# A change to a kernel

A Trainium2 kernel in raw Bass. Each change is traced through the code before it is run; then its result is given, and at the end why.

## The inputs

From the reference program:

~~~python
kernel_name = 'mk_conv_preact_d2_conv_nchw256_4965d5'
~~~

The reference program's inputs, by name, type and shape:

~~~text
x: float32 [8, 256, 56, 56]
L0_conv_dw_off_w: float32 [256, 1, 7, 7]
L0_conv_dw_off_b: float32 [256]
L0_conv_pw_off_w: float32 [18, 256, 1, 1]
L0_conv_pw_off_b: float32 [18]
L0_conv_dw_msk_w: float32 [256, 1, 7, 7]
L0_conv_dw_msk_b: float32 [256]
L0_conv_pw_msk_w: float32 [9, 256, 1, 1]
L0_conv_pw_msk_b: float32 [9]
L0_conv_weight: float32 [256, 256, 3, 3]
L0_conv_bias: float32 [256]
L1_conv_conv_w: float32 [256, 1024]
L1_conv_gamma: float32 [256]
L1_conv_beta: float32 [256]
~~~

## The kernel

This version passes the check below. Parts that the changes do not touch are left out, as marked.

~~~python
from contextlib import ExitStack
import concourse.bass as bass
from concourse import mybir
F32 = mybir.dt.float32
I32 = mybir.dt.int32
U32 = mybir.dt.uint32
ALU = mybir.AluOpType
ACT = mybir.ActivationFunctionType
B, C, H, W = 8, 256, 56, 56
P = 128
CH = C // P
HW = H * W
ROWS = 8
NG = H // ROWS
GP = ROWS * W
TROWS = 2
NT = ROWS // TROWS
TP = TROWS * W
K = 9
NO = 3 * K
KS = 7
PAD = KS // 2
WP = W + 2 * PAD
ZS = 4
ZX = W + ZS - 1
ZW = ROWS * ZX
TS = H + 2
TE = -(-TS * TS // TP) * TP
GATHERS = K * NT
SLOTS = 9
SBUFS = 6
SPLIT = 5 * NT
UH = H // 2
UR = ROWS // 2
UP = UH + 2
UCOL = 128
Y_AT = (4, 5)
RING = NG + 1
EPS = 1e-5
PRIMED = 1
def build(nc, x, pw, pwb, dw, dwb, wdef, bias, wl1, gamma, beta, ident_in, sel_in, gavg_in, grid_in, out):
    tables = [nc.dram_tensor(f"table{i}", (TE, 4, C), F32, kind="Internal").ap() for i in range(2)]
    x1_d = nc.dram_tensor("x1_d", (B, C, HW), F32, kind="Internal").ap()
    y_d = nc.dram_tensor("y_d", (B, C, HW), F32, kind="Internal").ap()
# ... lines 45 to 48 left out
    with ExitStack() as ctx:
        def sb(name, shape, dt=F32):
            return ctx.enter_context(nc.sbuf_tensor(name, shape, dt))
        def sem(name):
            return ctx.enter_context(nc.semaphore(name))
# ... lines 54 to 82 left out
        wt_ring = sb("wt_ring", [TP, RING, 4, GATHERS])
        idx_a = sb("idx_a", [TP, NT, K], U32)
        idx_b = sb("idx_b", [TP, NT, K], U32)
        wts = sb("wts", [TP, 3, NT, K])
        wts0 = sb("wts0", [TP, NT, K])
        slots_all = sb("slots", [P, SLOTS, 4, C])
        slots = slots_all[0:TP]
        comb = sb("comb", [TP, SBUFS, C])
# ... lines 91 to 102 left out
        banks = [ctx.enter_context(nc.psum_tensor(f"bank{i}", [P, 512], F32)) for i in range(8)]
# ... lines 104 to 122 left out
        idx_ready = sem("idx_ready")
# ... lines 124 to 126 left out
        gathered = [sem(f"gathered{i}") for i in range(SLOTS)]
        wts_staged = sem("wts_staged")
        wts0_staged = sem("wts0_staged")
        product = sem("product")
        partial = sem("partial")
        combined = sem("combined")
        comb_read = sem("comb_read")
# ... lines 134 to 157 left out
        N_LOADS = 16
        SETUP_DVE = 7
        l1_tmp = slots_all[:, 0:6, :, :].rearrange("p s a c -> p (s a c)")
        zeros = slots_all[:, 6:9, :, :].rearrange("p s a c -> p (s a c)")
        dw_tmp = x1img[:, 0, 0:2 * CH * KS * KS].rearrange("p (f c k) -> p f c k", f=2, c=CH)
        pwb_tmp = x1img[0:TP, 0, 512:512 + NO]
        grid_tmp = x1img[0:TP, 1, 0:NG * NT * NO].rearrange("p (t o) -> p t o", o=NO)
        dwb_wide = x1img[:, 0, 1024:1024 + 2 * CH * TP].rearrange("p (f c n) -> p f c n", f=2, c=CH)
        bias_row = x1img[0:TP, 0, 2048:2048 + NO]
        def gather_no(n):
            return n // NT, n % NT
        def after_combined(g, n):
            return g * GATHERS + (SLOTS + n + 1)
        def schedule(eng, norm_image, second_image, step):
            norm_image(0)
            with eng.Fori(0, NG) as j:
                step(0, None, None, j, 0, None)
            norm_image(1)
            with eng.Fori(0, NG) as j:
                step(1, 0, None, j, 1, 0)
            with eng.Fori(0, (B - 2) // 2) as pair:
                for i in range(2):
                    b = pair * 2 + (i + 1)
                    norm_image(b + 1)
                    second_image(b - 1)
                    with eng.Fori(0, NG) as j:
                        step(b + 1, b, b - 1, j, i, 1 - i)
            second_image(B - 2)
            with eng.Fori(0, NG) as j:
                step(None, B - 1, B - 2, j, None, 1)
            second_image(B - 1)
            with eng.Fori(0, NG) as j:
                step(None, None, B - 1, j, None, None)
        block = ctx.enter_context(nc.Block())
        @block.sync
        def _(sp):
            sp.sem_inc(rows_free, PRIMED)
            sp.sem_inc(ybuf_free, 2)
            for dst, src in (
                (w_def[:], wdef),
                (w_l1[:, :, 0, :], wl1[0].rearrange("(m p) o -> p m o", p=P)),
                (pw_s[:], pw),
                (bias_s[:], bias),
# ... lines 201 to 212 left out
                sp.dma_start(l1_tmp[:, i * CH * C:(i + 1) * CH * C].rearrange("p (m o) -> p m o", m=CH),
                             wl1[1 + i].rearrange("(m p) o -> p m o", p=P)).then_inc(loaded, 16)
            sp.wait_ge(zero_src, 1)
            for table in tables:
                sp.dma_start(table.rearrange("(p n) s c -> p n (s c)", p=TP),
                             slots[:, SLOTS - 1:SLOTS].rearrange("p n s c -> p n (s c)")
                             .broadcast_to((TP, TE // TP, 4 * C))).then_inc(zeroed, 16)
            def norm_image(b):
                for c in range(CH):
                    sp.wait_ge(norm["n"]["done"], 2 * b + c + PRIMED)
                    sp.dma_start(raw[:, :], x_v[bass.ds(b, 1), :, c, :].rearrange("b p n -> p (b n)"))\
                        .then_inc(raw_loaded, 16)
            def step(fb, bb, lb, j, fp, bp):
                if bb is not None:
                    g = bb * NG + j
                    sp.wait_ge(x1_ready, g * 2 + PRIMED)
                    sp.sem_inc(sp_passed, 1)
                    sp.dma_start(xres[:], x_v[bass.ds(bb, 1), :, :, bass.ds(j * GP, GP)]
                                 .rearrange("b p m n -> p (b m) n")).then_inc(xres_loaded, 16)
                if lb is not None:
                    for m in range(CH):
                        sp.wait_ge(y_ready, lb * (CH * NG) + j * CH + (m + 1) + PRIMED)
                        sp.sem_inc(sp_passed, 1)
                        sp.dma_start(y_v[bass.ds(lb, 1), :, m, bass.ds(j * GP, GP)]
                                     .rearrange("b p n -> p (b n)"), ybuf[:, m, :]).then_inc(y_stored[m], 16)
                if fb is not None:
                    f = fb * NG + j
                    first_two = isinstance(fb, int)
                    sp.wait_ge(rows_copied, f * 4 + 4 + PRIMED)
                    sp.wait_ge(zeroed, 2 * 16)
                    if not first_two:
                        sp.wait_ge(combined, (fb - 1) * (NG * GATHERS) + SLOTS)
                    for dy in range(2):
                        for dx in range(2):
                            first = j * (ROWS * TS) + ((1 - dy) * TS + (1 - dx))
                            span = tables[fp][bass.ds(first, ROWS * TS), 2 * dy + dx, :]
                            sp.dma_start(span.rearrange("(r e) c -> e r c", e=TS)[0:W], rows_t[:])\
                                .then_inc(table_written[fp], 16)
                if bb is not None:
                    sp.wait_ge(x1_ready, g * 2 + 2 + PRIMED)
                    sp.sem_inc(sp_passed, 1)
                    sp.dma_start(x1_v[bass.ds(bb, 1), :, :, bass.ds(j * GP, GP)]
                                 .rearrange("b p m n -> p (b m) n"),
                                 x1img[:, :, bass.ds(j * GP, GP)]).then_inc(x1_stored, 16)
                if fb is not None:
                    sp.wait_ge(table_written[fp], fb // 2 * (NG * 64) + (j * 64 + 64))
                    sp.sem_inc(rows_free, 1)
                if lb is not None:
                    for m in range(CH):
                        sp.wait_ge(y_stored[m], lb * (NG * 16) + (j * 16 + 16))
                        sp.sem_inc(ybuf_free, 1)
            def second_image(b):
                pass
            schedule(sp, norm_image, second_image, step)
# ... lines 267 to 270 left out
            def load_half(b, m):
                sp.dma_start(xpad[:, m].rearrange("p h w -> p (h w)")[:, 0:HW],
                             y_v[bass.ds(b, 1), :, m, :].rearrange("b p n -> p (b n)")).then_inc(in_y[m], 16)
                sp.dma_start(x1img[:, m, 0:HW],
                             x1_v[bass.ds(b, 1), :, m, :].rearrange("b p n -> p (b n)")).then_inc(in_x1[m], 16)
            def store_half(b, m):
                sp.wait_ge(sum_done, b * CH + (m + 1))
                sp.dma_start(out_v[bass.ds(b, 1), :, m, :].rearrange("b p n -> p (b n)"),
                             x1img[:, m, 0:HW]).then_inc(out_stored[m], 16)
# ... lines 280 to 283 left out
                    store_half(b, m)
                for m in range(CH):
                    sp.wait_ge(out_stored[m], b * 16 + 16)
                    load_half(b + 1, m)
            for m in range(CH):
                store_half(B - 1, m)
            for m in range(CH):
                sp.wait_ge(out_stored[m], B * 16)
        @block.gpsimd
        def _(pool):
            def norm_image(b):
                pass
            def step(fb, bb, lb, j, fp, bp):
                if bb is None:
                    return
                g = bb * NG + j
                ring = g % RING
                pool.wait_ge(idx_ready, g + 1 + PRIMED)
                def stage_indices(buf, n_staged):
                    nc.gpsimd.tensor_copy(buf[:].rearrange("p t k -> p (t k)"),
                                          idx_ring[:, bass.ds(ring, 1), :].rearrange("p a n -> p (a n)"))\
                        .then_inc(idx_staged, 1)
                    pool.wait_ge(idx_staged, g * 2 + n_staged)
                stage_indices(idx_a, 1)
                pool.wait_ge(table_written[bp], bb // 2 * (NG * 64) + NG * 64)
                for n in range(GATHERS):
                    k, t = gather_no(n)
                    if n == SPLIT:
                        stage_indices(idx_b, 2)
                    buf = idx_a if n < SPLIT else idx_b
                    pool.wait_ge(combined, after_combined(g, n - SLOTS))
                    pool.sem_inc(slot_claimed, 1)
                    pool.indirect_dma_start(
                        slots[:, n % SLOTS, :, :].rearrange("p s c -> p (s c)"), None,
                        tables[bp].rearrange("e s c -> e (s c)"),
                        bass.IndirectOffsetOnAxis(ap=buf[:, t, k:k + 1], axis=0),
                    ).then_inc(gathered[n % SLOTS], 16)
            def second_image(b):
                pass
            pool.wait_ge(setup_dve, SETUP_DVE)
            pool.wait_ge(zeroed, 2 * 16)
            schedule(pool, norm_image, second_image, step)
        @block.vector
        def _(dve):
# ... lines 328 to 348 left out
            for f in range(2):
                for c in range(CH):
                    last = nc.vector.tensor_scalar(dwb_wide[:, f, c, :], dwb_wide[:, f, c, :],
                                                   dwb_s[:, f, c:c + 1], None, ALU.add)
            last.then_inc(setup_dve, 1)
            src = [l1_tmp[:, i * CH * C:(i + 1) * CH * C].rearrange("p (m o) -> p m o", m=CH) for i in range(3)]
            sums = l1_tmp[:, 3 * CH * C:5 * CH * C].rearrange("p (a m o) -> p a m o", a=2, m=CH)
# ... lines 356 to 361 left out
            nc.vector.tensor_tensor(w_l1[:, :, 3, :], sums[:, 1], src[0], ALU.subtract)
            nc.vector.tensor_tensor(w_l1[:, :, 4, :], sums[:, 1], src[0], ALU.add).then_inc(setup_dve, 1)
            dve.wait_ge(setup_dve, 4)
            for i, s in ((1, scale), (2, scale), (3, scale), (4, -scale)):
                last = nc.vector.tensor_scalar(w_l1[:, :, i, :], w_l1[:, :, i, :], s, None, ALU.mult)
            last.then_inc(setup_dve, 1)
            dve.wait_ge(setup_pe, 1)
            nc.vector.tensor_tensor(bias_row, off_ps[0:TP, 0:NO], pwb_tmp, ALU.add).then_inc(setup_dve, 1)
            dve.wait_ge(setup_dve, 6)
            nc.vector.tensor_tensor(base[:], grid_tmp,
                                    bias_row.rearrange("p (a o) -> p a o", a=1).broadcast_to((TP, NG * NT, NO)),
                                    ALU.add).then_inc(setup_dve, 1)
            dve.wait_ge(setup_dve, SETUP_DVE)
            def norm_chain(kind, stats, n):
                s, q = norm[kind], nrm[kind]
                dve.sem_inc(dve_passed, 1)
                nc.vector.bn_aggr(q[:, 0:2], stats).then_inc(s["dve"], 1)
                dve.wait_ge(s["dve"], n * 5 + 1)
                nc.vector.scalar_tensor_tensor(q[:, 1:2], q[:, 0:1], q[:, 0:1], q[:, 1:2],
                                               ALU.mult, ALU.add).then_inc(s["dve"], 1)
                dve.wait_ge(s["pe"], n + 1)
                nc.vector.tensor_copy(q[:, 2:4], stat_ps[kind]).then_inc(s["dve"], 1)
                dve.wait_ge(s["dve"], n * 5 + 3)
                nc.vector.scalar_tensor_tensor(q[:, 6:7], q[:, 2:3], q[:, 2:3], q[:, 3:4],
                                               ALU.mult, ALU.subtract).then_inc(s["dve"], 1)
                dve.wait_ge(s["std"], n + 1)
                nc.vector.reciprocal(q[:, 4:5], q[:, 7:8]).then_inc(s["dve"], 1)
                dve.wait_ge(s["dve"], n * 5 + 5)
                nc.vector.tensor_scalar(q[:, 5:6], q[:, 2:3], q[:, 4:5], -1.0,
                                        ALU.mult, ALU.mult).then_inc(s["ready"], 1)
            def norm_image(b):
                for c in range(CH):
                    dve.wait_ge(raw_loaded, b * 32 + 16 * (c + 1))
                    for i in range(NG):
                        last = nc.vector.bn_stats(st_n[:, i, :], raw[:, i * GP:(i + 1) * GP])
                    last.then_inc(x1_stats, 1)
                    dve.wait_ge(x1_stats, b * 2 + (c + 1))
                    if c == 0:
                        dve.wait_ge(norm["n"]["done"], 2 * b + PRIMED)
                    else:
                        dve.wait_ge(norm["n"]["done"], 2 * b + 1 + PRIMED)
                    norm_chain("n", st_n[:].rearrange("p a b -> p (a b)"), b * 2 + c)
            def indices_and_weights(fb, j):
                f = fb * NG + j
                steps = 11
                first = f * steps
                def after(i):
                    dve.wait_ge(front_dve, first + i)
                dve.wait_ge(off_ready, f + 1 + PRIMED)
                nc.vector.tensor_tensor(pos[:], off_ps[0:TP, 0:NT * NO].rearrange("p (t o) -> p t o", o=NO),
                                        base[:, bass.ds(j * NT, NT), :], ALU.add).then_inc(front_dve, 1)
                after(1)
                nc.vector.tensor_scalar(clamped[:], pos[:, :, 0:2 * K], -1.0, float(H), ALU.max, ALU.min)\
                    .then_inc(front_dve, 1)
                after(2)
                nc.vector.tensor_copy(cell_i[:], clamped[:]).then_inc(front_dve, 1)
                after(3)
                nc.vector.tensor_copy(cell_r[:], cell_i[:]).then_inc(front_dve, 1)
                after(4)
                nc.vector.tensor_tensor(above[:], cell_r[:], clamped[:], ALU.is_gt).then_inc(front_dve, 1)
                after(5)
                nc.vector.tensor_tensor(cell[:], cell_r[:], above[:], ALU.subtract).then_inc(front_dve, 1)
                after(6)
                nc.vector.tensor_tensor(frac[:], clamped[:], cell[:], ALU.subtract).then_inc(front_dve, 1)
                nc.vector.scalar_tensor_tensor(row_f[:], cell[:, :, 0:K], float(TS), cell[:, :, K:2 * K],
                                               ALU.mult, ALU.add).then_inc(front_dve, 1)
                after(8)
                nc.vector.tensor_scalar(frac0[:], frac[:], -1.0, 1.0, ALU.mult, ALU.add).then_inc(front_dve, 1)
                ring = f % RING
                nc.vector.tensor_scalar(
                    idx_ring[:, bass.ds(ring, 1), :].rearrange("p a (t k) -> p (a t) k", t=NT), row_f[:],
                    float(TS + 1), None, ALU.add)
                nc.vector.tensor_tensor(my[:, 1], frac[:, :, 0:K], pos[:, :, 2 * K:NO], ALU.mult)\
                    .then_inc(front_dve, 1)
                after(9)
                nc.vector.tensor_tensor(my[:, 0], frac0[:, :, 0:K], pos[:, :, 2 * K:NO], ALU.mult)\
                    .then_inc(front_dve, 1)
                after(11)
                for cy in range(2):
                    for cx in range(2):
                        dst = wt_ring[:, bass.ds(ring, 1), 2 * cy + cx, :].rearrange("p a (t k) -> p (a t) k", t=NT)
                        last = nc.vector.tensor_tensor(dst, my[:, cy], (frac if cx else frac0)[:, :, K:2 * K],
                                                       ALU.mult)
                last.then_inc(idx_ready, 1)
            def step(fb, bb, lb, j, fp, bp):
                if fb is not None and bb is None:
                    indices_and_weights(fb, j)
                if bb is None:
                    if lb is not None:
                        for m in range(CH):
                            second_layer(lb, j, m)
                    return
                g = bb * NG + j
                dve.wait_ge(idx_ready, g + 1 + PRIMED)
                nc.vector.tensor_copy(wts[:].rearrange("p s t k -> p (s t k)"),
                                      wt_ring[:, bass.ds(g % RING, 1), 1:4, :].rearrange("p a s n -> p (a s n)"))\
                    .then_inc(wts_staged, 1)
                dve.wait_ge(wts_staged, g + 1)
                for k in range(K):
                    for corner in range(1, 4):
                        for t in range(NT):
                            n = k * NT + t
                            if corner == 1:
                                dve.wait_ge(product, g * GATHERS + (n + 1))
                            else:
                                dve.wait_ge(partial, g * (2 * GATHERS) + (k * 2 * NT + (corner - 2) * NT + t + 1))
                            ins = nc.vector.scalar_tensor_tensor(
                                comb[:, n % SBUFS, :], slots[:, n % SLOTS, corner, :],
                                wts[:, corner - 1, t, k:k + 1], comb[:, n % SBUFS, :], ALU.mult, ALU.add)
                            ins.then_inc(combined if corner == 3 else partial, 1)
                    if lb is not None and k - 1 in Y_AT:
                        second_layer(lb, j, Y_AT.index(k - 1))
                if fb is not None:
                    indices_and_weights(fb, j)
                dve.wait_ge(tap_done, g * K + K + PRIMED)
                dve.wait_ge(xres_loaded, g * 16 + 16)
                for m in range(CH):
                    dst = x1img[:, m, bass.ds(j * GP, GP)]
                    nc.vector.scalar_tensor_tensor(dst, out_ps[m][:, 0:GP], bias_s[:, m:m + 1], xres[:, m, :],
                                                   ALU.add, ALU.add).then_inc(x1_ready, 1)
                for m in range(CH):
                    dve.wait_ge(x1_ready, g * 2 + (m + 1) + PRIMED)
                    nc.vector.bn_stats(st_m[:, m, bass.ds(j, 1), :].rearrange("p a b -> p (a b)"),
                                       x1img[:, m, bass.ds(j * GP, GP)]).then_inc(bn_chain, 1)
            def second_layer(lb, j, m):
                done = lb * (CH * NG * 3) + j * (CH * 3) + 3 * m
                dve.wait_ge(u_copied, lb * (4 * (NG + 1) + 1) + j * 4 + 9 + PRIMED)
                u = upad[:, m]
                v = vert[:].rearrange("p (r two) w -> p r two w", two=2)
                for odd in range(2):
                    ins = nc.vector.scalar_tensor_tensor(
                        v[:, :, odd, :], u[:, bass.ds(j * UR + 1, UR), :], 3.0,
                        u[:, bass.ds(j * UR + 2 * odd, UR), :], ALU.mult, ALU.add)
                ins.then_inc(y_chain, 1)
                dve.wait_ge(y_chain, done + 1)
                w = resized[:].rearrange("p r (c two) -> p r c two", two=2)
                for odd in range(2):
                    ins = nc.vector.scalar_tensor_tensor(
                        w[:, :, :, odd], vert[:, :, 1:1 + UH], 3.0,
                        vert[:, :, 2 * odd:2 * odd + UH], ALU.mult, ALU.add)
                ins.then_inc(y_chain, 1)
                dve.wait_ge(y_chain, done + 2)
                dve.wait_ge(y_mm, lb * (CH * NG) + j * CH + (m + 1))
                dve.wait_ge(ybuf_free, lb * (CH * NG) + j * CH + (m + 1))
                nc.vector.tensor_tensor(ybuf[:, m, :], y_ps[:, 0:GP],
                                        resized[:].rearrange("p r w -> p (r w)"), ALU.add)\
                    .then_inc(y_ready, 1)
                dve.wait_ge(y_ready, lb * (CH * NG) + j * CH + (m + 1) + PRIMED)
                nc.vector.bn_stats(st_y[:, m, bass.ds(lb * NG + j, 1), :].rearrange("p a b -> p (a b)"),
                                   ybuf[:, m, :]).then_inc(y_chain, 1)
            def second_image(b):
                dve.wait_ge(bn_chain, b * (NG * 2) + NG * 2)
                for m in range(CH):
                    dve.wait_ge(x1_normed, b * (2 * NG + 2) + PRIMED)
                    norm_chain(f"m{m}", st_m[:, m].rearrange("p a b -> p (a b)"), b)
            schedule(dve, norm_image, second_image, step)
            dve.wait_ge(y_chain, B * CH * NG * 3)
            for m in range(CH):
                nc.vector.bn_aggr(bn[:, m, 0:2], st_y[:, m].rearrange("p a b -> p (a b)")).then_inc(bn_std, 1)
            for m in range(CH):
                dve.wait_ge(bn_std, 2 * CH)
                nc.vector.reciprocal(bn[:, m, 3:4], bn[:, m, 2:3]).then_inc(bn_std, 1)
            for m in range(CH):
                dve.wait_ge(bn_std, 3 * CH)
                nc.vector.tensor_tensor(bn[:, m, 4:5], bn[:, m, 3:4], gamma_s[:, m:m + 1], ALU.mult)\
                    .then_inc(bn_std, 1)
            for m in range(CH):
                dve.wait_ge(bn_std, 4 * CH)
                nc.vector.tensor_tensor(bn[:, m, 5:6], bn[:, m, 0:1], bn[:, m, 4:5], ALU.mult).then_inc(bn_std, 1)
            for m in range(CH):
                dve.wait_ge(bn_std, 5 * CH)
# ... lines 533 to 542 left out
        def _(act):
            def std(kind, n):
                s, q = norm[kind], nrm[kind]
                act.wait_ge(s["dve"], n * 5 + 4)
                nc.scalar.activation(q[:, 7:8], q[:, 6:7], ACT.Sqrt, bias=eps_s[:, 0:1], scale=-1.0)\
                    .then_inc(s["std"], 1)
            def norm_image(b):
                for c in range(CH):
                    n = b * 2 + c
                    std("n", n)
                    act.wait_ge(norm["n"]["ready"], n + 1)
                    act.wait_ge(z_ready, b * NG + PRIMED)
                    nc.scalar.activation(xpad[:, c, PAD:PAD + H, PAD:PAD + W],
                                         raw[:].rearrange("p (h w) -> p h w", w=W), ACT.Identity,
                                         bias=nrm["n"][:, 5:6], scale=nrm["n"][:, 4:5])\
                        .then_inc(norm["n"]["done"], 1)
            def step(fb, bb, lb, j, fp, bp):
                f = None if fb is None else fb * NG + j
                def stage_rows():
                    act.wait_ge(norm["n"]["done"], fb * 2 + 2 + PRIMED)
                    act.wait_ge(rows_turned, f * 4 + PRIMED)
                    for c in range(CH):
                        nc.scalar.copy(stage[:, c], xpad[:, c, bass.ds(j * ROWS + PAD, ROWS), PAD:PAD + W])\
                            .then_inc(staged, 1)
                def copy_rows(q):
                    act.wait_ge(rows_turned, f * 4 + (q + 1) + PRIMED)
                    if q == 0:
                        act.wait_ge(rows_free, f + PRIMED)
                    nc.scalar.copy(rows_t[:, 2 * q:2 * q + 2, :],
                                   rows_ps[0:W, :].rearrange("p (r c) -> p r c", r=2)).then_inc(rows_copied, 1)
                def copy_z():
                    act.wait_ge(z_ready, f + 1 + PRIMED)
                    act.wait_ge(off_ready, f + PRIMED)
                    for i in range(ZS):
                        part = slice(32 * i, 32 * i + 32)
                        nc.scalar.copy(z_s[part].rearrange("p (r w) -> p r w", w=W),
                                       z_ps[part, 0:ZW].rearrange("p (r w) -> p r w", w=ZX)[:, :, i:i + W])\
                            .then_inc(z_copied, 1)
                def copy_u():
                    act.wait_ge(u_ready, lb * (NG + 1) + (j + 2))
                    half_rows(bass.ds(j * UR + (1 + UR), UR))
                if lb is not None:
                    normalise(lb, bass.ds(j * GP + GP, GP))
                if bb is None:
                    if fb is not None:
                        stage_rows()
                        for q in range(4):
                            copy_rows(q)
                        copy_z()
                    if lb is not None:
                        copy_u()
                    return
                g = bb * NG + j
                if fb is not None:
                    stage_rows()
                act.wait_ge(idx_ready, g + 1 + PRIMED)
                nc.scalar.copy(wts0[:].rearrange("p t k -> p (t k)"),
                               wt_ring[:, bass.ds(g % RING, 1), 0, :].rearrange("p a n -> p (a n)"))\
                    .then_inc(wts0_staged, 1)
                act.wait_ge(wts0_staged, g + 1)
                def products(k):
                    for t in range(NT):
                        n = k * NT + t
                        act.wait_ge(gathered[n % SLOTS], g * (GATHERS // SLOTS * 16) + 16 * (n // SLOTS + 1))
                        act.wait_ge(comb_read, g * GATHERS + (n + 1))
                        nc.scalar.mul(comb[:, n % SBUFS, :], slots[:, n % SLOTS, 0, :], wts0[:, t, k:k + 1])\
                            .then_inc(product, 1)
                def copy_samples(k):
                    for c in range(CH):
                        if c == 0:
                            act.wait_ge(samp_ready, g * K + (k + 1))
                        else:
                            act.wait_ge(comb_read, g * GATHERS + (SBUFS + NT * (k + 1)))
                        act.wait_ge(tap_done, g * K + k + PRIMED)
                        nc.scalar.copy(samp[:, c, :], samp_ps[c][:, 0:GP]).then_inc(samp_copied, 1)
                products(0)
                for k in range(K):
                    if k + 1 < K:
                        products(k + 1)
                    copy_samples(k)
                    if fb is not None:
                        if k < 4:
                            copy_rows(k)
                        if k == KS - 1:
                            copy_z()
                    if lb is not None and k == 2:
                        copy_u()
            def normalise(b, cols):
                for m in range(CH):
                    nc.scalar.activation(x1img[:, m, cols], x1img[:, m, cols], ACT.Identity,
                                         bias=nrm[f"m{m}"][:, 5:6], scale=nrm[f"m{m}"][:, 4:5])\
                        .then_inc(x1_normed, 1)
            def half_rows(rows):
                for m in range(CH):
                    nc.scalar.copy(upad[:, m, rows, 1:1 + UH], u_ps[:, m]).then_inc(u_copied, 1)
                nc.scalar.copy(upad[:, :, rows, 0:1], u_ps[:, :, :, 0:1]).then_inc(u_copied, 1)
                nc.scalar.copy(upad[:, :, rows, UP - 1:UP], u_ps[:, :, :, UH - 1:UH]).then_inc(u_copied, 1)
            def second_image(b):
                act.wait_ge(x1_stored, b * (NG * 16) + NG * 16)
                for m in range(CH):
                    std(f"m{m}", b)
                for m in range(CH):
                    act.wait_ge(norm[f"m{m}"]["ready"], b + 1)
                    nc.scalar.copy(x1img[:, m, HW:HW + GP].rearrange("p (a n) -> p a n", a=UR),
                                   x1img[:, m:m + 1, HW - 2 * W:HW].broadcast_to((P, UR, 2 * W)))\
                        .then_inc(x1_extended, 1)
                normalise(b, slice(0, GP))
                act.wait_ge(x1_extended, b * CH + CH)
                act.wait_ge(y_ready, b * (CH * NG) + PRIMED)
                act.wait_ge(u_ready, b * (NG + 1) + 1)
                half_rows(slice(1, 1 + UR))
                act.wait_ge(u_copied, b * (4 * (NG + 1) + 1) + 4 + PRIMED)
                nc.scalar.copy(upad[:, :, 0, :], upad[:, :, 1, :]).then_inc(u_copied, 1)
            for primed in (norm["n"]["done"], x1_normed, u_copied, rows_copied, z_copied, samp_copied):
                act.sem_inc(primed, PRIMED)
            act.wait_ge(setup_dve, 1)
            schedule(act, norm_image, second_image, step)
            act.wait_ge(bn_std, CH)
            for m in range(CH):
                nc.scalar.activation(bn[:, m, 2:3], bn[:, m, 1:2], ACT.Sqrt, bias=eps_s[:, 0:1], scale=1.0)\
                    .then_inc(bn_std, 1)
            act.wait_ge(bn_std, 6 * CH)
            with act.Fori(0, B) as b:
                for m in range(CH):
                    act.wait_ge(in_y[m], b * 16 + 16)
                    y = xpad[:, m].rearrange("p h w -> p (h w)")[:, 0:HW]
                    nc.scalar.activation(y, y, ACT.Relu, bias=bn[:, m, 6:7], scale=bn[:, m, 4:5])\
                        .then_inc(relu_done, 1)
        @block.tensor
        def _(pe):
            pe.wait_ge(loaded, N_LOADS * 16)
            pe.wait_ge(setup_dve, 2)
            for f, lo, hi in ((0, 0, 2 * K), (1, 2 * K, NO)):
                for c in range(CH):
                    last = nc.tensor.matmul(off_ps[0:TP, lo:hi], dwb_wide[:, f, c, :], pw_s[:, c, lo:hi],
                                            start=(c == 0), stop=(c == CH - 1))
            last.then_inc(setup_pe, 1)
            pe.sem_inc(comb_read, SBUFS)
            for primed in (rows_turned, off_ready, z_ready, tap_done):
                pe.sem_inc(primed, PRIMED)
            pe.wait_ge(setup_dve, SETUP_DVE)
            def stat(kind, n):
                s = norm[kind]
                pe.wait_ge(s["dve"], n * 5 + 2)
                nc.tensor.matmul(stat_ps[kind], gavg[:], nrm[kind][:, 0:2], start=True, stop=True)\
                    .then_inc(s["pe"], 1)
            def norm_image(b):
                pe.wait_ge(idx_ready, b * NG + PRIMED)
                for c in range(CH):
                    stat("n", b * 2 + c)
            def step(fb, bb, lb, j, fp, bp):
                f = None if fb is None else fb * NG + j
                def z_rows(ky):
                    if ky == 0:
                        pe.wait_ge(norm["n"]["done"], fb * 2 + 2 + PRIMED)
                        pe.wait_ge(z_copied, f * ZS + PRIMED)
                    for h in range(2):
                        for c in range(CH):
                            rhs = xpad[:, c, bass.ds(j * ROWS + ky, ROWS), ZS * h:ZS * h + ZX]
                            ins = nc.tensor.matmul(z_ps[:, 0:ZW], w_z[:, c, ky, h, :], rhs,
                                                   start=(ky == 0 and h == 0 and c == 0),
                                                   stop=(ky == KS - 1 and h == 1 and c == CH - 1))
                    if ky == KS - 1:
                        ins.then_inc(z_ready, 1)
                def turn_rows(q):
                    if q == 0:
                        pe.wait_ge(staged, f * 2 + 2)
                    pe.wait_ge(rows_copied, f * 4 + q + PRIMED)
                    pe.sem_inc(pe_passed, 1)
                    for r in range(2):
                        for c in range(CH):
                            ins = nc.tensor.transpose(rows_ps[0:W, r * C + c * P:r * C + (c + 1) * P],
                                                      stage[:, c, 2 * q + r, :], ident[:])
                    ins.then_inc(rows_turned, 1)
                def offsets():
                    pe.wait_ge(z_copied, f * ZS + ZS + PRIMED)
                    pe.wait_ge(idx_ready, f + PRIMED)
                    for t in range(NT):
                        ins = nc.tensor.matmul(off_ps[0:TP, t * NO:(t + 1) * NO],
                                               z_s[:, t * TP:(t + 1) * TP], sel[:], start=True, stop=True)
                    ins.then_inc(off_ready, 1)
                def front(i):
                    if fb is None or i < 0:
                        return
                    if i < KS:
                        z_rows(i)
                    if i < 4:
                        turn_rows(i)
                def second_rows():
                    half_rows(lb, j + 1, bass.ds(j * GP + GP, GP))
                def second_layer(m):
                    if m == 0:
                        pe.wait_ge(y_ready, lb * (CH * NG) + j * CH + PRIMED)
                    else:
                        pe.wait_ge(y_ready, lb * (CH * NG) + j * CH + 1 + PRIMED)
                    for c in range(CH):
                        ins = nc.tensor.matmul(y_ps[:, 0:GP], w_l1[:, c, 0, m * P:(m + 1) * P],
                                               x1img[:, c, bass.ds(j * GP, GP)], start=(c == 0), stop=(c == CH - 1))
                    ins.then_inc(y_mm, 1)
                if bb is None:
                    if fb is not None:
# ... lines 744 to 752 left out
                def turn_samples(k):
                    for c in range(CH):
                        pe.wait_ge(samp_copied, g * (2 * K) + 2 * k + PRIMED)
                        for t in range(NT):
                            n = k * NT + t
                            pe.wait_ge(combined, after_combined(g, n))
                            ins = nc.tensor.transpose(samp_ps[c][:, t * TP:(t + 1) * TP],
                                                      comb[:, n % SBUFS, c * P:(c + 1) * P], ident[0:TP, 0:TP])
                            if c == CH - 1:
                                ins.then_inc(comb_read, 1)
                        if c == 0:
                            ins.then_inc(samp_ready, 1)
                def tap(k):
                    pe.wait_ge(samp_copied, g * (2 * K) + 2 * k + 2 + PRIMED)
                    if k == 0:
                        pe.wait_ge(x1_ready, g * 2 + PRIMED)
                    for m in range(CH):
                        for c in range(CH):
                            ins = nc.tensor.matmul(out_ps[m][:, 0:GP], w_def[:, c, k, m * P:(m + 1) * P],
                                                   samp[:, c, :], start=(k == 0 and c == 0),
                                                   stop=(k == K - 1 and c == CH - 1))
                    ins.then_inc(tap_done, 1)
                for k in range(K):
                    turn_samples(k)
# ... lines 777 to 787 left out
            def half_rows(b, piece, cols):
                pe.wait_ge(x1_normed, b * (2 * NG + 2) + piece * 2 + 2 + PRIMED)
                if isinstance(piece, int):
                    pe.wait_ge(u_copied, b * (4 * (NG + 1) + 1) + PRIMED)
# ... lines 792 to 801 left out
            def second_image(b):
                for m in range(CH):
                    stat(f"m{m}", b)
                half_rows(b, 0, slice(0, GP))
            schedule(pe, norm_image, second_image, step)
def kernel(**inputs):
# ... lines 808 to 839 left out
    for name, v in arrays.items():
        v = np.ascontiguousarray(v)
        feeds[f"in_{name}"] = v
        args.append(nc.dram_tensor(f"in_{name}", v.shape, mybir.dt.from_np(v.dtype), kind="ExternalInput").ap())
    out = nc.dram_tensor("result", (B, C, H, W), F32, kind="ExternalOutput").ap()
# ... lines 845 to 848 left out
~~~

## The check

Each version is built for the chip and then run in the instruction-level simulator with its race detector on. The run must end, and the outputs must be finite and agree with the reference within bounds. A version can fail by a data race, a semaphore race, a deadlock, NaN or inf, wrong values, a read of memory that it has not written, or a refusal by the build. The simulator fills memory that was never written with NaN and refuses most reads of bytes that still belong to an earlier tile. The race detector takes semaphore waits and drains, with what follows from them, as order. Queue order serves between TensorE's matmuls and transposes, except in the row-tile case below; on another engine it does not order a compute instruction's write after an earlier compute instruction's read, whatever the distance. It also counts as data races, when nothing orders them, two engines on one PSUM bank and 32-partition quadrant, reads included; two matmuls from different row tiles of one tiling mode into one bank and quadrant; and two Pool instructions in which different Q7 cores both read or both write the same 16 partitions, the cores being counted from each operand's start partition. A wait on an engine's compute instruction covers its earlier compute instructions. Most reads of SBUF or PSUM bytes last written under another tensor's name are refused, padding included.

## Change 1, to the kernel above

~~~diff
--- before.py
+++ after.py
@@ -168,11 +168,13 @@
             return n // NT, n % NT
         def after_combined(g, n):
             return g * GATHERS + (SLOTS + n + 1)
-        def schedule(eng, norm_image, second_image, step):
+        def schedule(eng, norm_image, second_image, step, first_tap=lambda g: None, last_front=lambda: None):
             norm_image(0)
-            with eng.Fori(0, NG) as j:
+            step(0, None, None, 0, 0, None)
+            with eng.Fori(1, NG) as j:
                 step(0, None, None, j, 0, None)
             norm_image(1)
+            first_tap(0)
             with eng.Fori(0, NG) as j:
                 step(1, 0, None, j, 1, 0)
             with eng.Fori(0, (B - 2) // 2) as pair:
@@ -182,9 +184,11 @@
                     second_image(b - 1)
                     with eng.Fori(0, NG) as j:
                         step(b + 1, b, b - 1, j, i, 1 - i)
+            last_front()
             second_image(B - 2)
-            with eng.Fori(0, NG) as j:
+            with eng.Fori(0, NG - 1) as j:
                 step(None, B - 1, B - 2, j, None, 1)
+            step(None, B - 1, B - 2, NG - 1, None, 1, last=True)
             second_image(B - 1)
             with eng.Fori(0, NG) as j:
                 step(None, None, B - 1, j, None, None)
@@ -222,7 +226,7 @@
                     sp.wait_ge(norm["n"]["done"], 2 * b + c + PRIMED)
                     sp.dma_start(raw[:, :], x_v[bass.ds(b, 1), :, c, :].rearrange("b p n -> p (b n)"))\
                         .then_inc(raw_loaded, 16)
-            def step(fb, bb, lb, j, fp, bp):
+            def step(fb, bb, lb, j, fp, bp, last=False):
                 if bb is not None:
                     g = bb * NG + j
                     sp.wait_ge(x1_ready, g * 2 + PRIMED)
@@ -293,7 +297,7 @@
         def _(pool):
             def norm_image(b):
                 pass
-            def step(fb, bb, lb, j, fp, bp):
+            def step(fb, bb, lb, j, fp, bp, last=False):
                 if bb is None:
                     return
                 g = bb * NG + j
@@ -401,8 +405,7 @@
                     else:
                         dve.wait_ge(norm["n"]["done"], 2 * b + 1 + PRIMED)
                     norm_chain("n", st_n[:].rearrange("p a b -> p (a b)"), b * 2 + c)
-            def indices_and_weights(fb, j):
-                f = fb * NG + j
+            def indices_and_weights(f, j):
                 steps = 11
                 first = f * steps
                 def after(i):
@@ -443,36 +446,46 @@
                         last = nc.vector.tensor_tensor(dst, my[:, cy], (frac if cx else frac0)[:, :, K:2 * K],
                                                        ALU.mult)
                 last.then_inc(idx_ready, 1)
-            def step(fb, bb, lb, j, fp, bp):
-                if fb is not None and bb is None:
-                    indices_and_weights(fb, j)
+            def combine(g, k):
+                for corner in range(1, 4):
+                    for t in range(NT):
+                        n = k * NT + t
+                        if corner == 1:
+                            dve.wait_ge(product, g * GATHERS + (n + 1))
+                        else:
+                            dve.wait_ge(partial, g * (2 * GATHERS) + (k * 2 * NT + (corner - 2) * NT + t + 1))
+                        nc.vector.scalar_tensor_tensor(
+                            comb[:, n % SBUFS, :], slots[:, n % SLOTS, corner, :],
+                            wts[:, corner - 1, t, k:k + 1], comb[:, n % SBUFS, :], ALU.mult, ALU.add)\
+                            .then_inc(combined if corner == 3 else partial, 1)
+            def first_tap(g):
+                dve.wait_ge(idx_ready, g + 1 + PRIMED)
+                dve.wait_ge(combined, after_combined(g, -1))
+                nc.vector.tensor_copy(wts[:].rearrange("p s t k -> p (s t k)"),
+                                      wt_ring[:, bass.ds(g % RING, 1), 1:4, :].rearrange("p a s n -> p (a s n)"))\
+                    .then_inc(wts_staged, 1)
+                dve.wait_ge(wts_staged, g + 1)
+                combine(g, 0)
+            def last_front():
+                indices_and_weights(B * NG - 1, NG - 1)
+            def step(fb, bb, lb, j, fp, bp, last=False):
+                last_group = (j + (NG - 1)) % NG
+                if fb is not None and bb is None and not isinstance(j, int):
+                    indices_and_weights(fb * NG + j - 1, last_group)
                 if bb is None:
                     if lb is not None:
                         for m in range(CH):
                             second_layer(lb, j, m)
                     return
                 g = bb * NG + j
-                dve.wait_ge(idx_ready, g + 1 + PRIMED)
-                nc.vector.tensor_copy(wts[:].rearrange("p s t k -> p (s t k)"),
-                                      wt_ring[:, bass.ds(g % RING, 1), 1:4, :].rearrange("p a s n -> p (a s n)"))\
-                    .then_inc(wts_staged, 1)
-                dve.wait_ge(wts_staged, g + 1)
-                for k in range(K):
-                    for corner in range(1, 4):
-                        for t in range(NT):
-                            n = k * NT + t
-                            if corner == 1:
-                                dve.wait_ge(product, g * GATHERS + (n + 1))
-                            else:
-                                dve.wait_ge(partial, g * (2 * GATHERS) + (k * 2 * NT + (corner - 2) * NT + t + 1))
-                            ins = nc.vector.scalar_tensor_tensor(
-                                comb[:, n % SBUFS, :], slots[:, n % SLOTS, corner, :],
-                                wts[:, corner - 1, t, k:k + 1], comb[:, n % SBUFS, :], ALU.mult, ALU.add)
-                            ins.then_inc(combined if corner == 3 else partial, 1)
+                for k in range(1, K):
+                    combine(g, k)
+                    if fb is not None and k == 4:
+                        indices_and_weights(fb * NG + j - 1, last_group)
                     if lb is not None and k - 1 in Y_AT:
                         second_layer(lb, j, Y_AT.index(k - 1))
-                if fb is not None:
-                    indices_and_weights(fb, j)
+                if not last:
+                    first_tap(g + 1)
                 dve.wait_ge(tap_done, g * K + K + PRIMED)
                 dve.wait_ge(xres_loaded, g * 16 + 16)
                 for m in range(CH):
@@ -514,7 +527,7 @@
                 for m in range(CH):
                     dve.wait_ge(x1_normed, b * (2 * NG + 2) + PRIMED)
                     norm_chain(f"m{m}", st_m[:, m].rearrange("p a b -> p (a b)"), b)
-            schedule(dve, norm_image, second_image, step)
+            schedule(dve, norm_image, second_image, step, first_tap, last_front)
             dve.wait_ge(y_chain, B * CH * NG * 3)
             for m in range(CH):
                 nc.vector.bn_aggr(bn[:, m, 0:2], st_y[:, m].rearrange("p a b -> p (a b)")).then_inc(bn_std, 1)
@@ -556,7 +569,23 @@
                                          raw[:].rearrange("p (h w) -> p h w", w=W), ACT.Identity,
                                          bias=nrm["n"][:, 5:6], scale=nrm["n"][:, 4:5])\
                         .then_inc(norm["n"]["done"], 1)
-            def step(fb, bb, lb, j, fp, bp):
+            def products(g, k):
+                for t in range(NT):
+                    n = k * NT + t
+                    act.wait_ge(gathered[n % SLOTS], g * (GATHERS // SLOTS * 16) + 16 * (n // SLOTS + 1))
+                    act.wait_ge(comb_read, g * GATHERS + (n + 1))
+                    nc.scalar.mul(comb[:, n % SBUFS, :], slots[:, n % SLOTS, 0, :], wts0[:, t, k:k + 1])\
+                        .then_inc(product, 1)
+            def first_tap(g):
+                act.wait_ge(idx_ready, g + 1 + PRIMED)
+                if not isinstance(g, int):
+                    act.wait_ge(product, g * GATHERS)
+                nc.scalar.copy(wts0[:].rearrange("p t k -> p (t k)"),
+                               wt_ring[:, bass.ds(g % RING, 1), 0, :].rearrange("p a n -> p (a n)"))\
+                    .then_inc(wts0_staged, 1)
+                act.wait_ge(wts0_staged, g + 1)
+                products(g, 0)
+            def step(fb, bb, lb, j, fp, bp, last=False):
                 f = None if fb is None else fb * NG + j
                 def stage_rows():
                     act.wait_ge(norm["n"]["done"], fb * 2 + 2 + PRIMED)
@@ -595,18 +624,6 @@
                 g = bb * NG + j
                 if fb is not None:
                     stage_rows()
-                act.wait_ge(idx_ready, g + 1 + PRIMED)
-                nc.scalar.copy(wts0[:].rearrange("p t k -> p (t k)"),
-                               wt_ring[:, bass.ds(g % RING, 1), 0, :].rearrange("p a n -> p (a n)"))\
-                    .then_inc(wts0_staged, 1)
-                act.wait_ge(wts0_staged, g + 1)
-                def products(k):
-                    for t in range(NT):
-                        n = k * NT + t
-                        act.wait_ge(gathered[n % SLOTS], g * (GATHERS // SLOTS * 16) + 16 * (n // SLOTS + 1))
-                        act.wait_ge(comb_read, g * GATHERS + (n + 1))
-                        nc.scalar.mul(comb[:, n % SBUFS, :], slots[:, n % SLOTS, 0, :], wts0[:, t, k:k + 1])\
-                            .then_inc(product, 1)
                 def copy_samples(k):
                     for c in range(CH):
                         if c == 0:
@@ -615,10 +632,11 @@
                             act.wait_ge(comb_read, g * GATHERS + (SBUFS + NT * (k + 1)))
                         act.wait_ge(tap_done, g * K + k + PRIMED)
                         nc.scalar.copy(samp[:, c, :], samp_ps[c][:, 0:GP]).then_inc(samp_copied, 1)
-                products(0)
                 for k in range(K):
                     if k + 1 < K:
-                        products(k + 1)
+                        products(g, k + 1)
+                    elif not last:
+                        first_tap(g + 1)
                     copy_samples(k)
                     if fb is not None:
                         if k < 4:
@@ -656,7 +674,7 @@
             for primed in (norm["n"]["done"], x1_normed, u_copied, rows_copied, z_copied, samp_copied):
                 act.sem_inc(primed, PRIMED)
             act.wait_ge(setup_dve, 1)
-            schedule(act, norm_image, second_image, step)
+            schedule(act, norm_image, second_image, step, first_tap)
             act.wait_ge(bn_std, CH)
             for m in range(CH):
                 nc.scalar.activation(bn[:, m, 2:3], bn[:, m, 1:2], ACT.Sqrt, bias=eps_s[:, 0:1], scale=1.0)\
@@ -687,10 +705,9 @@
                 nc.tensor.matmul(stat_ps[kind], gavg[:], nrm[kind][:, 0:2], start=True, stop=True)\
                     .then_inc(s["pe"], 1)
             def norm_image(b):
-                pe.wait_ge(idx_ready, b * NG + PRIMED)
                 for c in range(CH):
                     stat("n", b * 2 + c)
-            def step(fb, bb, lb, j, fp, bp):
+            def step(fb, bb, lb, j, fp, bp, last=False):
                 f = None if fb is None else fb * NG + j
                 def z_rows(ky):
                     if ky == 0:
~~~

### Trace

1. The diff, hunk by hunk.
- `schedule`: gains `first_tap` and `last_front`. It peels step j=0 of image 0 and the last back step (`last=True`), calls `first_tap(0)` after `norm_image(1)` and `last_front()` before `second_image(B - 2)`.
- sync and pool `step`: signature only.
- DVE `indices_and_weights(f, j)`: takes f directly. Touches `off_ps`, `base`, `idx_ring`, `wt_ring`, `front_dve`, `idx_ready`.
- DVE `combine`, `first_tap`, `last_front`, `step`: index work lags one group and runs at k == 4; tap 0 of g+1 runs at the end of step g. Touches `wts`, `comb`, `slots`, `product`, `partial`, `combined`, `wts_staged`.
- DVE `schedule` call passes both hooks.
- ACT `products`, `first_tap`: tap 0 of g+1 moves to k == 8 of step g. Touches `wts0`, `gathered`, `comb_read`, `product`.
- ACT `schedule` call passes `first_tap`.
- PE `norm_image`: `pe.wait_ge(idx_ready, b * NG + PRIMED)` is removed.

2. Which f values get their indices, and when? NG=7, PRIMED=1, GATHERS=36. The PE waits `idx_ready, f + PRIMED` at f=0 before any `indices_and_weights` in the passing code, so `idx_ready` starts at 1; the priming line is left out. Each call adds 1.
- Peeled step j=0 is a Python int: DVE skips it.
- `Fori(1, NG)`: j=1..6 give f=0..5. `idx_ready` ends at 7.
- `step(1, 0, None, j, 1, 0)`: f = 7 + j − 1 = 6..12, with `last_group` = 6 at j=0, then 0..5. That is the right `base` slice for each f.
- The last front step (fb=7, j=6) gives f=54, and `last_front()` gives f=55.
All 56 values come once and in order, so `first = f * steps` on `front_dve` still counts correctly.

3. Does the lag block the PE? `offsets()` for f needs `idx_ready >= f + 1`, that is indices f−1, which DVE makes in the same step number. They need `off_ready >= f + PRIMED`, the offsets of f−1, from the step before. The position of `offsets()` in the PE step is in left-out lines. No cycle appears in the printed lines.

4. Ring slots. In back step g (fb = bb+1), DVE writes slot (g+6) % 8, while `first_tap` reads (g+1) % 8 and Pool reads g % 8. At g=0 those are 6, 1 and 0. The previous tenant of the written slot is group g−2; Pool's second copy of it ended before its gathers n ≥ 20, which DVE has consumed through `product`. The ring is ordered.

5. `first_tap(0)` after `norm_image(1)`. DVE needs `idx_ready >= 2` (value 7) and `combined >= after_combined(0, -1)` = 9. Pool's first wait in the passing code is `after_combined(0, -9)` = 1 with nothing combined, which fits a priming of SLOTS = 9. ACT needs `gathered[0..3] >= 16`; Pool needs `table_written[0] >= 448`, reached after the sync engine's step j=6 of image 0. That needs only ACT's `copy_rows`, which precede `norm_image(1)`. ACT's `norm_image(1)` waits `z_ready >= 8`, given by the seven front steps. This start goes through.

6. Overwrites of `wts` and `wts0`. DVE waits `combined >= (g+1)*36 + 9` before the copy, the count after all 36 corner-3 ops of g, so earlier reads are complete. ACT waits `product, g * GATHERS` before overwriting `wts0`; at g=0 there is no earlier reader. Both hazards have a closing wait.

7. `first_tap(g + 1)` inside one image, g=0. ACT at k=8 runs `products(1, 0)` before `copy_samples(8)`.
- `comb_read >= 36 + n + 1` = 37..40. With the priming of 6 this needs 31..34 increments, so n=33 of group 0 must be read. That is the c=1 pass of `turn_samples(8)`.
- `turn_samples(8)` waits `samp_copied >= 16 + 1`, met after `copy_samples(7)`, and `combined` for n=32..35, made by `combine(0, 8)` from `products(0, 8)`, issued at k=7.
- `gathered[0] >= 64 + 16`: Pool in step g=1 waits `idx_ready >= 3`, `table_written[0] >= 448` and `combined >= 36 + 1` (28 increments). All are met.
Within an image the early tap can run.

8. The same at an image boundary, g=6 (bb=0, fb=1, j=6). `last` is False, so ACT calls `first_tap(7)` at k=8 and waits `gathered[0] >= 7*64 + 16`.
- Pool reaches g=7 in the pair loop: pair=0, i=0, b=1, `step(2, 1, 0, 0, 0, 1)`, so bp=1. It waits `idx_ready >= 9`; DVE made f=7 in step g=1, so that passes.
- Next comes `pool.wait_ge(table_written[bp], bb // 2 * (NG * 64) + NG * 64)` = 448 on table 1. This needs all seven groups of image 1, the last written by the sync engine in its step g=6.

9. Can the sync engine issue those writes? In `step(1, 0, None, 6, 1, 0)` it waits `x1_ready >= 13` (groups 0..5, met), loads `xres`, then waits `rows_copied >= 13*4 + 4 + 1` = 57. ACT's `copy_rows(0..3)` run at k=0..3 of the same step, before k=8. `first_two` is True for fb=1. The four DMAs are issued before `wait_ge(x1_ready, g * 2 + 2 + PRIMED)`, so table 1 reaches 448 without the end of DVE's step. For later images the extra wait is `combined >= (fb - 1) * 252 + 9`, all groups of images before bb, long met. The gathers of g=7 are issued, DVE's `combine(7, 0)` completes and `x1_ready` follows. The suspected cycle does not form. At g=48, `first_tap(49)` needs f=49, made in step g=43.

10. The removed PE wait. In the passing code `norm_image(b)` held the PE until `idx_ready >= b*7 + 1`, that is until DVE had finished indices f = 7b−1, the last read of `off_ps` in the image. Now f = 7b−1 is computed after `norm_image(b)`, at k == 4 of the next step.
- For b=1: the PE writes offsets f=6 into `off_ps[0:TP, 0:108]` with `start=True`, then `stat("n", 2)` and `stat("n", 3)` write `stat_ps["n"]`, and DVE reads `off_ps` only in step g=0.
- The wait stood directly in front of `stat("n", ...)`, which matters if `stat_ps["n"]` shares the bank of `off_ps`. The bank assignments are in left-out lines 104 to 122, so sharing cannot be settled.
- Timing side: `stat("n", n)` waits `s["dve"] >= n*5 + 2`, a DVE increment that covers every earlier DVE read, including indices 7b−2. DVE then waits `s["pe"], n + 1` before going on, so both stat matmuls are complete before the read of f = 7b−1. No two engines meet on that bank unordered.
- Data side: the Trainium skill, "PSUM — Partial Sum Buffer", states that a first matmul clears written-bits over its bank and quadrants and leaves the data readable. The offsets groups are single `start=True, stop=True` matmuls, so only overlapping columns could spoil them, and no printed line shows that.

11. `stat("m0")`, `stat("m1")` in `second_image` use the same `s["dve"]` and `s["pe"]` handshake. `last_front()` precedes `second_image(6)` on DVE, so its read of `off_ps` (after `off_ready >= 57`) is covered too.

12. Do `comb` slots collide across `norm_image`? Tap 0 of g+1 holds slots 0..3 (n % 6; 36 % 6 = 0) until `turn_samples(0)`, and nothing between touches `comb`. `products(g+1, 1)` on slots 4, 5, 0, 1 waits on `comb_read` as before. ACT's `norm_image` needs `z_ready`, made in the previous PE step.

13. New expressions. `(j + (NG - 1)) % NG` is a register modulo of the form of `g % RING`; operands and engines are unchanged. With `last=True`, g=55 is an int and no tap of group 56 is issued, so Pool's 56 groups match the counts.

14. Weighing. No printed line gives a deadlock, an unordered overwrite or a wrong count. The riskiest access is DVE's delayed read of `off_ps` across `norm_image`, closed in time by `dve.wait_ge(s["pe"], n + 1)` and by `pe.wait_ge(idx_ready, f + PRIMED)` in `offsets()`. The remaining risk is the unseen bank layout and PE order. The forecast is a pass.

Verdict before the run: it passes the check (chance of passing: 66 in 100).

### Result

The version passed the check.

## Why change 1 passed

A near version failed with a data race:

~~~text
RaceCondition: Single-core race (core 0)
WRITE(wts0) without proper synchronization with prior op READ(wts0) which is Activation instruction #136, but this WRITE is only synchronized with Activation instructions through #131.
Prior Instruction I-6110 : ACT Activation wait:S[comb_read]>=R[Activation_tmp_6107] out=[dt.float32@comb_set+512:[[1536, 112], [1, 256]]] in=[dt.float32@slots_set+5120:[[9216, 112], [1, 256]], 0, dt.float32@wts0_set+8:[[36, 112], [1, 1]], 0] func=ActivationFunctionType.Identity  update:S[product]++1
[cut]
~~~

From that version to this one:

~~~diff
--- before.py
+++ after.py
@@ -461,4 +461,5 @@
             def first_tap(g):
                 dve.wait_ge(idx_ready, g + 1 + PRIMED)
+                dve.wait_ge(combined, after_combined(g, -1))
                 nc.vector.tensor_copy(wts[:].rearrange("p s t k -> p (s t k)"),
                                       wt_ring[:, bass.ds(g % RING, 1), 1:4, :].rearrange("p a s n -> p (a s n)"))\
@@ -578,4 +579,6 @@
             def first_tap(g):
                 act.wait_ge(idx_ready, g + 1 + PRIMED)
+                if not isinstance(g, int):
+                    act.wait_ge(product, g * GATHERS)
                 nc.scalar.copy(wts0[:].rearrange("p t k -> p (t k)"),
                                wt_ring[:, bass.ds(g % RING, 1), 0, :].rearrange("p a n -> p (a n)"))\
~~~

The easiest place to break is the refill of `wts0` in ScalarE's `first_tap(g + 1)`. It now stands at k = 8, ahead of `copy_samples(8)`, with no wait yet covering `products(g, 8)`, which read `wts0[:, t, k:k + 1]`. The rule comes from the check and the message: on a compute engine other than TensorE, queue order does not order a write after an earlier read. Whether ScalarE on a chip would misorder this pair is open (not run).

In the passing kernel the copy followed the previous step's `copy_samples(8)`. Its `comb_read` wait of g·36 + 6 + 36 covered all 36 transposes that increment `comb_read` and, through `combined` and `product`, all 36 products. After the move, the last such wait is in `copy_samples(7)`, g·36 + 6 + 32, which covers n up to 31.

The near version's message fits. The unordered read I-6110 has `comb_set+512` (slot 2), `slots_set+5120` (slot 5) and `wts0_set+8` (t = 0, k = 8). That is n = 32, since 32 % 6 = 2 and 32 % 9 = 5, the first uncovered product. `act.wait_ge(product, g * GATHERS)` closes it: called with g + 1, it waits for all 36 products of group g before the copy. The call `first_tap(0)` skips the wait and has no earlier reader.

The trace in hindsight. Step 6 decided it by naming `act.wait_ge(product, g * GATHERS)`. Step 14 ranked the delayed `off_ps` read as riskiest, while the near version's failure lay at `wts0`. Step 5's "needs only ACT's `copy_rows`" is false: the table writes also wait on `zeroed >= 32`, which the two setup DMAs meet. Steps 2 and 5 inferred the primings of `idx_ready` (1) and `combined` (9) from printed waits, since the lines that set them are left out. Step 3 rested on the unseen position of `offsets()` and step 10 on unseen bank assignments. The pass settles for the simulator that there is no cycle through `offsets()`, and no conflict or overwrite between `stat_ps` and `off_ps`.

To carry over. When a change moves the refill of a staging buffer earlier on the engine that also reads it, find which wait covered the last reads at the old position and count which reads are still covered at the new one. Any uncovered read needs a wait that covers it, or an explicit drain, before the copy; here the wait is on the readers' own semaphore, `product`.
